# A change to a kernel

A Trainium2 kernel in Tile for eight cores. Each change is traced through the code before it is run; then its result is given, and at the end why.

## The inputs

From the reference program:

~~~python
kernel_name = 'mk_vit_tower_d1_tok_img768_r4_6ebbcb'
~~~

The reference program's inputs, by name, type and shape, before any split over the cores:

~~~text
x: bfloat16 [32, 3, 96, 96]
L0_tok_W: bfloat16 [192, 768]
L0_tok_b: bfloat16 [192]
L0_attn_w_norm1: bfloat16 [192]
L0_attn_W_in: bfloat16 [384, 192]
L0_attn_W_gate: bfloat16 [384, 192]
L0_attn_W_xproj: bfloat16 [128, 384]
L0_attn_W_dt: bfloat16 [384, 96]
L0_attn_b_dt: bfloat16 [384]
L0_attn_A_log: bfloat16 [384, 16]
L0_attn_D_skip: bfloat16 [384]
L0_attn_W_out: bfloat16 [192, 384]
L0_attn_w_ffn_norm: bfloat16 [192]
L0_attn_W_up: bfloat16 [512, 192]
L0_attn_W_gate_ffn: bfloat16 [512, 192]
L0_attn_W_down: bfloat16 [192, 512]
L0_ffn_scale: bfloat16 [192]
L0_ffn_gate_w: bfloat16 [16, 192]
L0_ffn_gate_b: bfloat16 [16]
L0_ffn_w1: bfloat16 [16, 192, 384]
L0_ffn_b1: bfloat16 [16, 384]
L0_ffn_w2: bfloat16 [16, 192, 192]
L0_ffn_b2: bfloat16 [16, 192]
~~~

## The kernel

This version passes the check below.

~~~python
from contextlib import ExitStack
import math
from concourse import mybir
import concourse.bass as bass
from concourse.masks import make_identity
from concourse.libnrt import PhysicalAddress, get_dma_mask_from_physical, logical_to_physical_core_id
BF = mybir.dt.bfloat16
F32 = mybir.dt.float32
A = mybir.AluOpType
F = mybir.ActivationFunctionType
E = mybir.EngineType
NT = 144
SPLIT = ((0, 3), (3, 3), (6, 3), (9, 3), (12, 2), (14, 2))
NDG = 9
ONE2 = 1.0019375085830688
ALPHA = 1.702
CL = 7.0 * ALPHA
SMAX = CL / (1.0 + math.exp(-CL))
LNEXP = "natural_log_exp_and_others"
KK = (96, 98)
def input_shard_spec():
    return {"x": (("core_a", "core_b", "hbm"), None, None, None)}
def kernel(tc, ins, outs):
    nc = tc.nc
    ins = {k: v[tuple(slice(None) for _ in v.shape)] for k, v in ins.items()}
    outs = [v[tuple(slice(None) for _ in v.shape)] for v in outs]
    act = nc.scalar.activation
    vec = nc.vector
    gp = nc.gpsimd
    mm = nc.tensor.matmul
    tr = nc.tensor.transpose
    with ExitStack() as st:
        cp = st.enter_context(tc.sbuf_pool(name="const", bufs=1))
        pp = st.enter_context(tc.psum_pool(name="ps", bufs=1))
        st.enter_context(tc.manual_schedule(engines={E.Activation, E.PE, E.DVE, E.Pool}))
        def S(shape, dt, name):
            return cp.tile(shape, dt, name=name)
        nbk = [0]
        def bank(dt=F32, tag="bk"):
            bufs = 3 if tag == "bk" else 1
            nbk[0] += 1
            return pp.tile([128, 512 if dt == F32 else 1024], dt, name=f"{tag}{nbk[0]}", tag=tag, bufs=bufs)
        x_sb = S([72, 1536], BF, "x_sb")
        xsrc = ins["x"].rearrange("b c (hp py) w -> (b c hp) (py w)", py=16)
        wt_sb = S([128, 2, 768], BF, "wt_sb")
        nc.sync.dma_start(out=wt_sb[0:96], in_=ins["L0_tok_W"].rearrange("(j p) d -> p j d", p=96))
        nc.scalar.dma_start(out=x_sb[:, 0:768], in_=xsrc[:, 0:768])
        nc.sync.dma_start(out=x_sb[:, 768:1536], in_=xsrc[:, 768:1536])
        alog = S([128, 3, 16], BF, "alog")
        nc.sync.dma_start(out=alog[:], in_=ins["L0_attn_A_log"].rearrange("(p j) s -> p j s", j=3))
        wdt = S([128, 3, 96], BF, "wdt")
        nc.scalar.dma_start(out=wdt[:], in_=ins["L0_attn_W_dt"].rearrange("(p j) d -> p j d", j=3))
        wx = S([128, 384], BF, "wx")
        nc.scalar.dma_start(out=wx[:], in_=ins["L0_attn_W_xproj"])
        junk = S([128, 256], BF, "junk")
        xp = S([128, 2, 6, 128], BF, "xp")
        brow = S([128, 192], BF, "brow")
        browc = S([128, 192], BF, "browc")
        bmc = S([128, 1], BF, "bmc")
        nwmb = S([128, 6], BF, "nwmb")
        bdt = S([128, 384], BF, "bdt")
        ident = S([128, 128], BF, "ident")
        vec.memset(junk[:].bitcast(F32), 0.0)
        make_identity(nc, ident[:])
        gp.memset(wt_sb[96:128].bitcast(F32), 0.0)
        vec.memset(xp[64:128].bitcast(F32), 0.0)
        ones = S([128, NT], BF, "ones")
        vec.memset(ones[:], 1.0)
        vec.memset(bdt[:].bitcast(F32), 0.0)
        vec.memset(browc[:].bitcast(F32), 0.0)
        vec.memset(bmc[:], 0.0)
        nc.sync.dma_start(out=brow[0:1, :], in_=ins["L0_tok_b"].unsqueeze(0))
        wga = S([128, 3, 192], BF, "wga")
        nc.sync.dma_start(out=wga[:], in_=ins["L0_attn_W_gate"].rearrange("(p j) d -> p j d", j=3))
        win = S([128, 3, 192], BF, "win")
        nc.sync.dma_start(out=win[:], in_=ins["L0_attn_W_in"].rearrange("(p j) d -> p j d", j=3))
        wn1 = S([96, 2], BF, "wn1")
        nc.sync.dma_start(out=wn1[:], in_=ins["L0_attn_w_norm1"].rearrange("(j p) -> p j", p=96))
        nc.sync.dma_start(out=bdt[0:1, :], in_=ins["L0_attn_b_dt"].unsqueeze(0))
        dsk = S([128, 3], BF, "dsk")
        nc.sync.dma_start(out=dsk[:], in_=ins["L0_attn_D_skip"].rearrange("(p j) -> p j", j=3))
        wout = S([96, 2, 384], BF, "wout")
        nc.sync.dma_start(out=wout[:], in_=ins["L0_attn_W_out"].rearrange("(j p) d -> p j d", p=96))
        wgf = S([128, 4, 192], BF, "wgf")
        nc.sync.dma_start(out=wgf[:], in_=ins["L0_attn_W_gate_ffn"].rearrange("(p j) d -> p j d", j=4))
        wup = S([128, 4, 192], BF, "wup")
        nc.sync.dma_start(out=wup[:], in_=ins["L0_attn_W_up"].rearrange("(p j) d -> p j d", j=4))
        wdn = S([96, 2, 512], BF, "wdn")
        nc.sync.dma_start(out=wdn[:], in_=ins["L0_attn_W_down"].rearrange("(j p) d -> p j d", p=96))
        wfn = S([96, 2], BF, "wfn")
        nc.sync.dma_start(out=wfn[:], in_=ins["L0_attn_w_ffn_norm"].rearrange("(j p) -> p j", p=96))
        scl = S([96, 2], BF, "scl")
        nc.sync.dma_start(out=scl[:], in_=ins["L0_ffn_scale"].rearrange("(j p) -> p j", p=96))
        gw = S([16, 192], BF, "gw")
        nc.sync.dma_start(out=gw[:], in_=ins["L0_ffn_gate_w"])
        b2 = S([128, 192], BF, "b2")
        cst = S([128, 4], F32, "cst")
        for i, v in enumerate((1e-11, 1e-5, 1e-6, 1e-10)):
            vec.memset(cst[:, i:i + 1], v)
        eps_n1, eps_ln, eps_f, eps_t = (cst[:, i:i + 1] for i in range(4))
        bc = S([128, NT], BF, "bc")
        id32 = S([96, 96], F32, "id32")
        vec.memset(bc[:].bitcast(F32), 0.0)
        wT = S([128, NT], BF, "wT")
        wra = S([128, 2, 128], BF, "wra")
        gp.memset(wra[:].bitcast(F32), 0.0)
        repl = S([128, 16, 8], BF, "repl")
        gwT = S([98, 2, 16], BF, "gwT")
        tT = S([98, 2, NT], BF, "tT")
        w1 = S([98, 2, 2, 3072], BF, "w1")
        w2 = S([128, 24, 192], BF, "w2")
        gp.memset(b2[:].bitcast(F32), 0.0)
        gp.memset(gwT[96:98, :, :], 0.0)
        gp.memset(tT[96:98, 1, :], 1.0)
        vec.memset(w1[96:98, 1, 0, :].bitcast(F32), 0.0)
        gp.memset(w1[96:98, 1, 1, :].bitcast(F32), ONE2)
        nc.sync.dma_start(out=b2[0:16, :], in_=ins["L0_ffn_b2"])
        nc.sync.dma_start(out=gwT[96:97, 1, :], in_=ins["L0_ffn_gate_b"].unsqueeze(0))
        for gl in range(2):
            for kk in range(2):
                nc.sync.dma_start(
                    out=w1[0:96, kk, gl, :].rearrange("p (e f) -> p e f", e=16),
                    in_=ins["L0_ffn_w1"][:, kk * 96:(kk + 1) * 96, gl * 192:(gl + 1) * 192].rearrange("e p f -> p e f"),
                )
            nc.sync.dma_start(out=w1[96:97, 1, gl, :].rearrange("p (e f) -> p e f", e=16), in_=ins["L0_ffn_b1"][:, gl * 192:(gl + 1) * 192].unsqueeze(0))
        nc.sync.dma_start(out=w2[:], in_=ins["L0_ffn_w2"].rearrange("e i h -> (e i) h").rearrange("(p k) h -> p k h", k=24))
        at = {}
        for (s0, n) in SPLIT:
            for j in range(3):
                at[(s0, n, j)] = S([128, 2, n, 72], BF, f"a{s0}_{j}")
                gp.memset(at[(s0, n, j)][:].rearrange("p h s (b l) -> p (h s b) l", l=36)[:, :, 0], 0.0)
        gp.tensor_copy(id32[:], ident[0:96, 0:96])
        gp.tensor_copy(repl[:], ident[:, 0:16].unsqueeze(2).to_broadcast([128, 16, 8]))
        dbank = pp.tile([128, 512], F32, name="dbank", tag="dum", bufs=1)
        nwarm = [0]
        def warm(n, cols=256):
            for _ in range(n):
                mm(dbank[:, 0:cols], junk[:, 0:128], junk[:, 0:cols], start=(nwarm[0] == 0), stop=False, skip_group_check=True)
                nwarm[0] += 1
        yp2 = dbank[:, 256:256 + NT]
        def mean(v, l, r):
            mm(dbank[0:72, 400 + v:401 + v], l, r, start=False, stop=False, skip_group_check=True)
        def flat(t):
            return t.rearrange("p a b -> p (a b)")
        def j2(t):
            return t.rearrange("p (j t) -> p j t", j=2)
        def bc2(t):
            return t.unsqueeze(1).to_broadcast([96, 2, NT])
        def js(j):
            return slice(j * NT, (j + 1) * NT)
        def colsum(src, tag="bx"):
            ps = bank(tag=tag)
            for j in range(2):
                mm(ps[0:96, 0:NT], ones[0:96, 0:96], src[:, js(j)], start=(j == 0), stop=(j == 1))
            return ps
        def lnn(ps, scale, bias, nm):
            l = S([96, NT], F32, nm)
            act(l[:], ps[0:96, 0:NT], F.Ln, scale=scale, bias=bias[0:96, :])
            return l
        def prepT(name, src, nj, pin, ncol, kt, rows, st=None, tag="bk"):
            dst = S([rows, ncol, nj * pin], BF, name)
            pb = bank(BF, tag=tag)
            for k in range(ncol):
                for j in range(nj):
                    o = k * nj * pin + j * pin
                    sv = src[:, j, k * kt:(k + 1) * kt] if st is None else src[:, j, k::st]
                    tr(pb[0:kt, o:o + pin], sv, ident[0:pin, 0:pin])
            return dst, pb
        nc.scalar.preload_act_table_set(LNEXP)
        warm(11)
        xT = S([128, 2, 432], BF, "xT")
        wtT = S([128, 2, 3, 192], BF, "wtT")
        xv = x_sb[:].rearrange("q (y w x) -> q y w x", y=16, w=6)
        nwm = S([128, 6], F32, "nwm")
        Am = S([128, 48], F32, "Am")
        def xperm(hf):
            pv = xp[0:72, hf].rearrange("q w (y x) -> q w y x", x=16)
            sv = xv[:, hf * 8:(hf + 1) * 8].rearrange("q y w x -> q w y x")
            vec.tensor_copy(pv, sv)
        def xtr(hf):
            pb = bank(BF, tag=("bx", "y")[hf])
            for w in range(6):
                tr(pb[:, w * 72:(w + 1) * 72], xp[:, hf, w, :], ident[:, 0:72])
            return pb
        wms = bank(tag="aux")
        wbk = [bank(BF), bank(BF)]
        for hf in range(2):
            for c in range(3):
                for j in range(2):
                    k0 = c * 256 + hf * 128
                    o = hf * 3 + c
                    mm(wms[:, o:o + 1], wt_sb[0:96, j, k0:k0 + 128], ones[0:96, 0:1], start=(j == 0), stop=(j == 1))
        def wtr(hf):
            for c in range(3):
                for j in range(2):
                    o = c * 192 + j * 96
                    k0 = c * 256 + hf * 128
                    tr(wbk[hf][:, o:o + 96], wt_sb[:, j, k0:k0 + 128], ident[:, 0:96])
        xperm(0)
        vec.tensor_scalar(nwm[:], wms[:, 0:6], -1.0 / 192, None, A.mult)
        xperm(1)
        act(Am[:], flat(alog[:]), F.Exp)
        vec.tensor_scalar(Am[:], Am[:], -1.0, None, A.mult)
        wtr(0)
        xpb0 = xtr(0)
        wtr(1)
        for c in range(3):
            act(wtT[:, 0, c, :], wbk[0][:, c * 192:(c + 1) * 192], F.Identity, bias=nwm[:, c:c + 1])
        bsm = S([1, 2], F32, "bsm")
        vec.reduce_sum(bsm[:, 0:1], brow[0:1, :], axis=mybir.AxisListType.X)
        vec.tensor_copy(xT[:, 0, :], xpb0[:, 0:432])
        vec.tensor_tensor(wtT[:, 1], wbk[1][:, 0:576].rearrange("p (c h) -> p c h", c=3), nwm[:, 3:6].unsqueeze(2).to_broadcast([128, 3, 192]), A.add)
        vec.tensor_scalar(bsm[:, 1:2], bsm[:, 0:1], -1.0 / 192, None, A.mult)
        vec.tensor_scalar(browc[0:1, :], brow[0:1, :], bsm[:, 1:2], None, A.add)
        xpb1 = xtr(1)
        act(xT[:, 1, :], xpb1[:, 0:432], F.Copy)
        wgaT, pbg = prepT("wgaT", wga, 3, 128, 2, 96, 96, tag="hc2")
        act(flat(wgaT[:]), pbg[0:96, 0:768], F.Copy)
        act(nwmb[:], nwm[:], F.Copy)
        act(bmc[0:1, :], bsm[:, 1:2], F.Copy)
        hps = bank()
        for hf in range(2):
            xr = xT[:, hf, :].rearrange("p (v c q) -> p c q v", v=2, c=3)
            for c in range(3):
                for j in range(2):
                    mm(hps[0:96, js(j)], wtT[:, hf, c, j * 96:(j + 1) * 96], xr[:, c], start=(hf == 0 and c == 0 and j == 0), stop=False, skip_group_check=True)
        for j in range(2):
            mm(hps[0:96, js(j)], browc[:, j * 96:(j + 1) * 96], ones[:], start=False, stop=True, skip_group_check=True)
        dg = S([128, NDG, 3, 128], BF, "dg")
        ddg = S([128, 3, 128], BF, "ddg")
        DV = ((8, 2), (8, 1), (8, 0), (7, 2))
        def diag(s, j):
            c = j * 16 + s
            if (s, j) in DV:
                vec.tensor_scalar(dg[:, s, j, :], ident[:], Am[:, c:c + 1], None, A.mult)
            else:
                gp.tensor_tensor(dg[:, s, j, :], ident[:], Am[:, c:c + 1].to_broadcast([128, 128]), A.mult)
        diag(*DV[3])
        diag(*DV[2])
        diag(*DV[1])
        diag(*DV[0])
        sq = S([96, 2 * NT], BF, "sq")
        act(sq[:], hps[0:96, 0:288], F.Square)
        wdtT, pbd = prepT("wdtT", wdt, 3, 128, 1, 96, 96, tag="bx")
        wxT = S([128, 3, 32], BF, "wxT")
        pbx = bank(BF, tag="aux")
        for k in range(3):
            tr(pbx[:, k * 128:(k + 1) * 128], wx[:, k::3], ident[:])
        vec.tensor_copy(wdtT[:, 0, :], pbd[0:96, 0:384])
        vec.tensor_copy(wxT[:], pbx[:, 0:384].rearrange("p (k r) -> p k r", k=3)[:, :, 96:128])
        vps = colsum(sq[:], "bk")
        hcw = S([96, 2 * NT], F32, "hcw")
        for j in range(2):
            vec.tensor_scalar(hcw[:, js(j)], hps[0:96, js(j)], wn1[:, j:j + 1], None, A.mult)
        winT, pbi = prepT("winT", win, 3, 128, 2, 96, 96, tag="y")
        vec.tensor_copy(flat(winT[:]), pbi[0:96, 0:768])
        pms = []
        def pmat(k):
            pm = bank(tag=("aux", "bk", "hc2")[k])
            mm(pm[:, 0:384], wx[0:96, k::3], wdtT[:, 0, :], start=True, stop=True)
            pms.append(pm)
        mT = S([128, 3, 384], BF, "mT")
        ln1 = lnn(vps, (1 + 1e-6) / 192, eps_n1, "ln1")
        rn = S([96, NT], F32, "rn")
        act(rn[:], ln1[:], F.Exp, scale=-0.5)
        nc.scalar.preload_act_table(F.Sigmoid)
        for k in range(3):
            pmat(k)
        warm(6)
        hn = S([96, 2 * NT], BF, "hn")
        vec.tensor_tensor(j2(hn[:]), j2(hcw[:]), bc2(rn[:]), A.mult)
        hc = S([96, 2 * NT], F32, "hc")
        vec.tensor_copy(mT[:, 1, :], pms[1][:, 0:384])
        vec.tensor_copy(mT[:, 2, :], pms[2][:, 0:384])
        vsb = S([96, NT], F32, "vsb")
        ru = S([96, NT], F32, "ru")
        gps = bank(tag="bx")
        zps = bank(tag="y")
        for (ps, w) in ((gps, wgaT), (zps, winT)):
            for j in range(3):
                for k in range(2):
                    mm(ps[:, js(j)], w[:, k, j * 128:(j + 1) * 128], hn[:, js(k)], start=(k == 0), stop=(k == 1))
        sg = (S([128, NT], F32, "sg0"), S([128, 288], F32, "sg1"))
        z = S([128, 432], BF, "z")
        jparts = (slice(0, NT), slice(NT, 3 * NT))
        for sl, t in zip(jparts, sg):
            act(t[:], gps[:, sl], F.Sigmoid)
        act(mT[:, 0, :], pms[0][:, 0:384], F.Copy)
        nc.scalar.preload_act_table_set(LNEXP)
        def mkddg(j):
            vec.tensor_scalar(ddg[:, j, :], ident[:], dsk[:, j:j + 1], None, A.mult)
        mkddg(0)
        mkddg(1)
        vec.tensor_tensor(z[:, jparts[0]], zps[:, jparts[0]], sg[0][:], A.mult)
        vec.tensor_tensor(z[:, jparts[1]], zps[:, jparts[1]], sg[1][:], A.mult)
        vec.tensor_copy(vsb[:], vps[0:96, 0:NT])
        vec.tensor_copy(hc[:], hps[0:96, 0:288])
        for s in range(NDG):
            for j in range(3):
                if (s, j) not in DV:
                    diag(s, j)
        warm(4)
        dps0 = bank(tag="bx")
        dps12 = bank(tag="hc2")
        dps = (dps0[:, 0:NT], dps12[:, 0:NT], dps12[:, NT:2 * NT])
        def mdps(k, j):
            mm(dps[j], mT[:, k, j * 128:(j + 1) * 128], z[:, js(k)], start=False, stop=(k == 2), skip_group_check=True)
        for j in range(3):
            mm(dps[j], bdt[:, j::3], ones[:], start=(j < 2), stop=False, skip_group_check=True)
        for j in range(3):
            mdps(0, j)
        for j in range(3):
            mdps(1, j)
            mdps(2, j)
        bbp = bank(tag="y")
        for i in range(3):
            for k in range(3):
                mm(bbp[:, js(i)], wxT[:, k, i:i + 1].to_broadcast([128, 128]), z[:, js(k)], start=(k == 0), stop=(k == 2))
        xps = bank(tag="aux")
        for k in range(3):
            mm(xps[0:32, 0:NT], wxT[:, k, :], z[:, js(k)], start=(k == 0), stop=(k == 2))
        btp = bank()
        for h in range(2):
            for k in range(3):
                mm(btp[0:72, h * 16:(h + 1) * 16], z[:, k * NT + h * 72:k * NT + (h + 1) * 72], wxT[:, k, 0:16], start=(k == 0), stop=(k == 2))
        bt = S([72, 2, 16], F32, "bt")
        Bd = S([72, 2, 16, 72], BF, "Bd")
        def mkbd(s0, n):
            gp.tensor_tensor(
                Bd[:, :, s0:s0 + n, :],
                ident[0:72, 0:72].unsqueeze(1).unsqueeze(1).to_broadcast([72, 2, n, 72]),
                bt[:, :, s0:s0 + n].unsqueeze(3).to_broadcast([72, 2, n, 72]),
                A.mult,
            )
        def mkbda(s):
            for h in range(2):
                act(Bd[:, h, s, :], ident[0:72, 0:72], F.Copy, scale=bt[:, h, s:s + 1])
        dmn = S([128, 432], F32, "dmn")
        del_ = S([128, 432], F32, "del_")
        dt = S([128, 432], BF, "dt")
        dtz = S([128, 432], BF, "dtz")
        Bb = S([128, 2, 3, 72], BF, "Bb")
        Cb = S([128, 2, 16, 72], BF, "Cb")
        vec.tensor_scalar(dmn[:, jparts[0]], dps[0], 30.0, None, A.min)
        vec.tensor_scalar(dmn[:, jparts[1]], dps12[:, 0:288], 30.0, None, A.min)
        def bcast(lo, k):
            pb = bank()
            for i in range(k):
                mm(pb[:, js(i)], ident[:, lo + i:lo + i + 1].to_broadcast([128, 128]), bc[:], start=True, stop=True)
            dst = Cb[:, :, lo - 16:lo - 16 + k, :].rearrange("p h s t -> p s h t")
            act(dst, pb[:, 0:k * NT].rearrange("p (s h t) -> p s h t", s=k, h=2), F.Copy)
        mkddg(2)
        s0_, s1_ = jparts
        act(dmn[:, s0_], dmn[:, s0_], F.Exp)
        act(del_[:, s0_], dmn[:, s0_], F.Ln, bias=1.0)
        act(dmn[:, s1_], dmn[:, s1_], F.Exp)
        act(bc[0:32, :], xps[0:32, 0:NT], F.Copy)
        act(del_[:, s1_], dmn[:, s1_], F.Ln, bias=1.0)
        act(Bb[:].rearrange("p h s t -> p s h t"), bbp[:, 0:432].rearrange("p (s h t) -> p s h t", s=3, h=2), F.Copy)
        yps = bank(tag="y")
        ydst = (yps[:, 0:NT], yps[:, NT:2 * NT], yp2)
        vec.tensor_tensor(dt[:, s0_], dps[0], del_[:, s0_], A.max)
        vec.tensor_copy(flat(bt[:]), btp[0:72, 0:32])
        vec.tensor_tensor(dtz[:, s0_], dt[:, s0_], z[:, s0_], A.mult)
        vec.tensor_tensor(dt[:, s1_], dps12[:, 0:288], del_[:, s1_], A.max)
        chunks = [(s0, n, j) for (s0, n) in SPLIT for j in range(3)]
        def exps(c):
            s0, n, j = c
            if s0 < NDG:
                pb = bank()
                pv = pb[:, 0:n * NT].rearrange("p (h s t) -> p h s t", h=2, s=n)
                for i in range(n):
                    mm(pv[:, :, i, :], dg[:, s0 + i, j, :], dt[:, js(j)].rearrange("p (h t) -> p h t", h=2), start=True, stop=True)
                act(at[c][:].rearrange("p h s (b l) -> p (h s b) l", l=36)[:, :, 1:36], pb[:, 0:n * NT].rearrange("p (q l) -> p q l", l=36)[:, :, 1:36], F.Exp)
            else:
                dv = dt[:, js(j)].rearrange("p (h b l) -> p h b l", h=2, l=36)[:, :, :, 1:36]
                for s in range(n):
                    av = at[c][:, :, s, :].rearrange("p h (b l) -> p h b l", l=36)[:, :, :, 1:36]
                    act(av, dv, F.Exp, scale=Am[:, j * 16 + s0 + s:j * 16 + s0 + s + 1])
        bx, hs = {}, {}
        dtT = S([72, 2, 384], BF, "dtT")
        def f4(t):
            return t.rearrange("p h s t -> p (h s t)")
        def mkdtT():
            pb = bank(BF)
            for j in range(3):
                for h in range(2):
                    tr(pb[0:72, h * 384 + j * 128:h * 384 + (j + 1) * 128], dtz[:, j * NT + h * 72:j * NT + (h + 1) * 72], ident[:])
            act(flat(dtT[:]), pb[0:72, 0:768], F.Copy)
        def mkbx(c, eng):
            s0, n, j = c
            t = S([128, 2, n, 72], BF, f"bx{s0}_{j}")
            dv = dtz[:, js(j)].rearrange("p (h t) -> p h t", h=2).unsqueeze(2).to_broadcast([128, 2, n, 72])
            eng.tensor_tensor(t[:], dv, Bb[:, :, s0:s0 + n, :], A.mult)
            bx[c] = f4(t[:])
        def pebx(i):
            s0, n, j = c = C[i]
            pb = bank(tag="bx" if i % 2 else ("hc2" if i < 12 else "bk"))
            for h in range(2):
                mm(pb[:, h * n * 72:(h + 1) * n * 72], dtT[:, h, j * 128:(j + 1) * 128], Bd[:, h, s0:s0 + n, :].rearrange("p s t -> p (s t)"), start=True, stop=True)
            bx[c] = pb[:, 0:n * NT]
        def scan(c):
            s0, n, j = c
            hs[c] = S([128, 2, n, 72], BF, f"hs{s0}_{j}")
            vec.tensor_tensor_scan(f4(hs[c][:]), f4(at[c][:]), bx[c], 0.0, A.mult, A.add)
        def mkhc(c, eng, h=slice(0, 2)):
            s0, n, j = c
            eng.tensor_tensor(hs[c][:, h], hs[c][:, h], Cb[:, h, s0:s0 + n, :], A.mult)
        def ymm(c):
            s0, n, j = c
            for s in range(n):
                mm(ydst[j].rearrange("p (h t) -> p h t", h=2), ident[:], hs[c][:, :, s, :], start=False, stop=(s0 + s == 15), skip_group_check=True)
        def nbc(t, i):
            return t[:, i:i + 1].to_broadcast([128, 96])
        def acc2(out, l, r, start=False, stop=False):
            mm(out, l, r, start=start, stop=stop, skip_group_check=True)
        u3 = S([96, 2 * NT], F32, "u3")
        def uchain():
            gp.tensor_tensor(j2(u3[:]), j2(hc[:]), bc2(ru[:]), A.mult)
        preps = {}
        cs = bank(tag="aux")
        nws = S([128, 7], F32, "nws")
        nwsb = S([128, 7], BF, "nwsb")
        def prep(i):
            if i == 0:
                for k in range(3):
                    for j in range(2):
                        mm(cs[:, k:k + 1], wout[:, j, k::3], ones[0:96, 0:1], start=(j == 0), stop=(j == 1))
                for k in range(4):
                    for j in range(2):
                        mm(cs[:, 3 + k:4 + k], wdn[:, j, k::4], ones[0:96, 0:1], start=(j == 0), stop=(j == 1))
                act(nws[:], cs[:, 0:7], F.Copy, scale=-1.0 / 192)
                act(nwsb[:], cs[:, 0:7], F.Copy, scale=-1.0 / 192)
            elif i == 1:
                preps["woutT"], pb = prepT("woutT", wout, 2, 96, 3, 128, 128, st=3)
                act(flat(preps["woutT"][:]), pb[:, 0:576], F.Copy)
            elif i == 2:
                preps["wgfT"], pb = prepT("wgfT", wgf, 4, 128, 2, 96, 96)
                act(flat(preps["wgfT"][:]), pb[0:96, 0:1024], F.Copy)
            elif i == 3:
                preps["wupT"], pb = prepT("wupT", wup, 4, 128, 2, 96, 96)
                preps["wupP"] = pb
            elif i == 4:
                preps["wdnT"], pb = prepT("wdnT", wdn, 2, 96, 4, 128, 128, st=4)
                for k in range(4):
                    vec.tensor_scalar(preps["wdnT"][:, k, :], pb[:, k * 192:(k + 1) * 192], nws[:, 3 + k:4 + k], None, A.add)
            elif i == 5:
                pb = bank(BF)
                for k in range(2):
                    tr(pb[0:96, k * 16:(k + 1) * 16], gw[:, k * 96:(k + 1) * 96], ident[0:16, 0:16])
                vec.tensor_copy(flat(gwT[0:96]), pb[0:96, 0:32])
        C = chunks
        warm(4)
        exps(C[0])
        warm(2)
        mkbx(C[0], vec)
        vec.tensor_tensor(dtz[:, s1_], dt[:, s1_], z[:, s1_], A.mult)
        mkbx(C[1], vec)
        scan(C[0])
        exps(C[1])
        exps(C[2])
        bcast(16, 3)
        mkdtT()
        exps(C[3])
        warm(8)
        mkbd(3, 3)
        mkbx(C[2], gp)
        mkbd(9, 3)
        mkbd(12, 4)
        pebx(3)
        pebx(4)
        bcasts = {0: (19, 3), 2: (22, 3), 4: (25, 3), 6: (28, 2), 8: (30, 2)}
        prep_at = {8: 0, 13: 1, 14: 2, 16: 3}
        dve_hc = (0, 14, 16, 17)
        pend = []
        def open_post(q):
            if q == 0:
                acc2(ops[0:96, 0:288], id32[:], u3[:], start=True)
            else:
                acc2(H2, id32[:], v3[:], start=True)
        def xmean(v):
            for hf in range(2):
                for c in range(3):
                    o = v * 216 + c * 72
                    mean(v, xT[:, hf, o:o + 72], nwmb[:, hf * 3 + c:hf * 3 + c + 1])
            mean(v, ones[:, 0:72], bmc[:])
        nC = len(C)
        for i, c in enumerate(C):
            if i > 0:
                scan(c)
            if i in (0, 1, 2):
                mkbda(6 + i)
            if i == 2:
                for j in range(3):
                    mm(ydst[j], ddg[:, j, :], z[:, js(j)], start=(j == 0), stop=False, skip_group_check=True)
            if i >= 1:
                if i - 1 == nC - 2:
                    pend.append((i + 3, i - 1))
                elif i - 1 in dve_hc:
                    mkhc(C[i - 1], vec)
                    pend.append((i + 1, i - 1))
                else:
                    mkhc(C[i - 1], gp)
                    pend.append((i + 3, i - 1))
            if i + 2 < nC and i + 2 > 4:
                pebx(i + 2)
            if i in bcasts:
                bcast(*bcasts[i])
            if i + 4 < nC:
                exps(C[i + 4])
            if i == 6:
                l2 = S([96, NT], F32, "ln2")
                act(l2[:], vsb[:], F.Ln, scale=1.0 / 192, bias=eps_ln[0:96, :])
                act(ru[:], l2[:], F.Exp, scale=-0.5)
            if i == 9:
                uchain()
            for q in [q for q in pend if q[0] <= i]:
                ymm(C[q[1]])
                pend.remove(q)
            if i in prep_at:
                prep(prep_at[i])
            if i == 12:
                ops = bank(tag="aux")
                open_post(0)
            if i in (7, 10):
                xmean((7, 10).index(i))
            warm((1, 1, 1, 1, 1, 1, 1, 1, 1, 1, 1, 0, 0, 0, 0, 0, 0, 0)[i])
        mkhc(C[-2], vec)
        mkhc(C[-1], vec)
        hc2p = bank(tag="hc2")
        H2 = hc2p[0:96, 0:288]
        v3 = S([96, 2 * NT], F32, "v3")
        vec.tensor_tensor(v3[:], u3[:], hc[:], A.add)
        ybv = [S([128, NT], BF, f"yb{j}") for j in range(3)]
        for q in pend:
            ymm(C[q[1]])
        act(ybv[1][:], ydst[1], F.Copy)
        act(ybv[0][:], ydst[0], F.Copy)
        ymm(C[-1])
        vec.tensor_copy(ybv[2][:], yp2)
        def wup_evac(k):
            act(preps["wupT"][:, k, :], preps["wupP"][0:96, k * 512:(k + 1) * 512], F.Copy)
        wup_evac(0)
        prep(4)
        woutT, wgfT, wupT, wdnT = (preps[k] for k in ("woutT", "wgfT", "wupT", "wdnT"))
        def yout(k):
            for j in range(2):
                acc2(ops[0:96, js(j)], woutT[:, k, j * 96:(j + 1) * 96], ybv[k][:], stop=(k == 2))
        def yout2(k):
            for j in range(2):
                acc2(hc2p[0:96, js(j)], woutT[:, k, j * 96:(j + 1) * 96], ybv[k][:])
                acc2(hc2p[0:96, js(j)], nbc(nwsb, k), ybv[k][:])
            for v in range(2):
                mean(v, ybv[k][:, v::2], nwsb[:, k:k + 1])
        yout(1)
        yout(0)
        yout(2)
        open_post(2)
        sq1 = S([96, 2 * NT], BF, "sq1")
        act(sq1[:], ops[0:96, 0:288], F.Square)
        wup_evac(1)
        xw1 = S([96, 2 * NT], F32, "xw1")
        for j in range(2):
            vec.tensor_scalar(xw1[:, js(j)], ops[0:96, js(j)], wfn[:, j:j + 1], None, A.mult)
        fps = colsum(sq1[:])
        yout2(0)
        yout2(1)
        ln3 = lnn(fps, 1.0 / 192, eps_f, "ln3")
        rf = S([96, NT], F32, "rf")
        act(rf[:], ln3[:], F.Exp, scale=-0.5)
        nc.scalar.preload_act_table(F.Silu)
        hf_ = S([96, 2 * NT], BF, "hf_")
        vec.tensor_tensor(j2(hf_[:]), j2(xw1[:]), bc2(rf[:]), A.mult)
        yout2(2)
        prep(5)
        ff = S([128, 4, NT], BF, "ff")
        fbk = {}
        for half in range(2):
            for (nm, w, tag) in (("g", wgfT, "bk"), ("u", wupT, ("bk", "aux")[half])):
                fbk[nm, half] = bank(tag=tag)
        for nm, w in (("g", wgfT), ("u", wupT)):
            for half in range(2):
                for i in range(2):
                    m0 = (half * 2 + i) * 128
                    for k in range(2):
                        mm(fbk[nm, half][:, js(i)], w[:, k, m0:m0 + 128], hf_[:, js(k)], start=(k == 0), stop=(k == 1))
        gs = [S([128, 288], BF, f"gs{half}") for half in range(2)]
        for half in range(2):
            act(gs[half][:], fbk["g", half][:, 0:288], F.Silu)
        vec.tensor_tensor(flat(ff[:, 0:2, :]), fbk["u", 0][:, 0:288], gs[0][:], A.mult)
        for i in range(2):
            vec.tensor_tensor(ff[:, 2 + i, :], fbk["u", 1][:, js(i)], gs[1][:, js(i)], A.mult)
        nc.scalar.preload_act_table_set(LNEXP)
        for k in range(4):
            for j in range(2):
                acc2(hc2p[0:96, js(j)], wdnT[:, k, j * 96:(j + 1) * 96], ff[:, k, :], stop=(k == 3))
        for k in range(4):
            for v in range(2):
                mean(v, ff[:, k, v::2], nwsb[:, 3 + k:4 + k])
        sq2 = S([96, 2 * NT], BF, "sq2")
        act(sq2[:], H2, F.Square)
        hcw2 = S([96, 2 * NT], F32, "hcw2")
        for j in range(2):
            vec.tensor_scalar(hcw2[:, js(j)], hc2p[0:96, js(j)], scl[:, j:j + 1], None, A.mult)
        h2s = S([96, 2 * NT], F32, "h2s")
        vec.tensor_copy(h2s[:], H2)
        v2 = colsum(sq2[:])
        ln4 = lnn(v2, (1 + 1e-5) / 192, eps_t, "ln4")
        rt = S([96, NT], F32, "rt")
        act(rt[:], ln4[:], F.Exp, scale=-0.5)
        ln5 = lnn(v2, 1.0 / 192, eps_ln, "ln5")
        ru2 = S([96, NT], F32, "ru2")
        act(ru2[:], ln5[:], F.Exp, scale=-0.5)
        nc.scalar.preload_act_table(F.Silu)
        for j in range(2):
            vec.tensor_tensor(tT[0:96, j, :], hcw2[:, js(j)], rt[:], A.mult)
        res = S([96, 2 * NT], F32, "res")
        gp.tensor_tensor(j2(res[:]), j2(h2s[:]), bc2(ru2[:]), A.mult)
        gp.tensor_tensor(res[:], res[:], h2s[:], A.add)
        mneg = S([72, 2], F32, "mneg")
        warm(8)
        ag, SL = {}, {}
        sv_, lv_ = {}, {}
        TG = ("bk", "bk", "bk", "bx", "hc2", "aux")
        POOL_G = (1, 2, 4, 5)
        ubk = {}
        def upmm(g, gl, km):
            if (g, gl) not in ubk:
                ubk[g, gl] = bank(tag=TG[(2 * g + gl) % 6])
            ps = ubk[g, gl]
            for i, (m, k) in enumerate(km):
                mm(ps[:, js(m)], w1[0:KK[k], k, gl, g * 3 + m::24], tT[0:KK[k], k, :], start=(k == 0 and m == 0), stop=(k == 1), skip_group_check=True)
        MK = [(m, k) for m in range(3) for k in range(2)]
        KM = [(m, k) for k in range(2) for m in range(3)]
        upmm(0, 0, KM)
        lps = bank(tag="aux")
        for hf in range(2):
            for k in range(2):
                mm(lps[0:72, hf * 16:(hf + 1) * 16], tT[0:KK[k], k, hf * 72:(hf + 1) * 72], gwT[0:KK[k], k, :], start=(k == 0), stop=(k == 1))
        vec.tensor_scalar(mneg[:], dbank[0:72, 400:402], -1.0, None, A.mult)
        lg = S([72, 2, 16], F32, "lg")
        vec.tensor_copy(flat(lg[:]), lps[0:72, 0:32])
        m8 = S([72, 2, 8], F32, "m8")
        for hf in range(2):
            vec.max(out=m8[:, hf, :], in_=lg[:, hf, :])
        dd = S([72, 2, 16], F32, "dd")
        vec.tensor_tensor(dd[:], lg[:], m8[:, :, 0:1].to_broadcast([72, 2, 16]), A.subtract)
        th = S([72, 2, 16], F32, "th")
        act(th[:], dd[:], F.Tanh, scale=0.5)
        mk = S([72, 2, 16], F32, "mk")
        vec.tensor_tensor(mk[:], lg[:], m8[:, :, 3:4].to_broadcast([72, 2, 16]), A.is_ge)
        nu = S([72, 2, 16], F32, "nu")
        vec.scalar_tensor_tensor(nu[:], th[:], 1.0, mk[:], A.add, A.mult)
        de = S([72, 2, 16], F32, "de")
        vec.tensor_scalar(de[:], th[:], -1.0, 1.0, A.mult, A.add)
        vec.reciprocal(de[:], de[:])
        vec.tensor_tensor(nu[:], nu[:], de[:], A.mult)
        sm = S([72, 2], F32, "sm")
        vec.reduce_sum(sm[:], nu[:], axis=mybir.AxisListType.X)
        vec.reciprocal(sm[:], sm[:])
        vec.tensor_tensor(wra[0:72, :, 0:16], nu[:], sm[:].unsqueeze(2).to_broadcast([72, 2, 16]), A.mult)
        def up(g, parts=(0, 1)):
            for gl in parts:
                if (g, gl) != (0, 0):
                    upmm(g, gl, MK)
                ps = ubk[g, gl]
                if gl == 0:
                    sv_[g] = S([128, 432], BF, f"sl{g}")
                    act(sv_[g][:], ps[:, 0:432], F.Silu, scale=ALPHA)
                else:
                    lv_[g] = S([128, 432], BF, f"lc{g}")
                    act(lv_[g][:], ps[:, 0:432], F.Copy, scale=1.0 / ALPHA)
        def clipl(g):
            vec.tensor_scalar(lv_[g][:], lv_[g][:], 8.0 / ALPHA, -6.0 / ALPHA, A.min, A.max)
        def glu(g):
            SL[g] = S([128, 432], BF, f"SL{g}")
            if g in POOL_G:
                vec.tensor_scalar(sv_[g][:], sv_[g][:], SMAX, None, A.min)
                gp.tensor_tensor(SL[g][:], sv_[g][:], lv_[g][:], A.mult)
            else:
                vec.scalar_tensor_tensor(SL[g][:], sv_[g][:], SMAX, lv_[g][:], A.min, A.mult)
        wbs = S([128, NT], BF, "wbs")
        def agm(g, eng=vec):
            ag[g] = S([128, 3, NT], BF, f"ag{g}")
            eng.tensor_tensor(ag[g][:], SL[g][:].rearrange("p (m t) -> p m t", m=3), wbs[:].unsqueeze(1).to_broadcast([128, 3, NT]), A.mult)
        def down(g):
            for j in range(2):
                for m in range(3):
                    acc2(acc[j][0:96, 0:NT], w2[:, g * 3 + m, j * 96:(j + 1) * 96], ag[g][:, m, :], stop=(g == 5 and m == 2))
        up(0)
        up(1)
        up(2)
        up(3)
        wTp = bank(tag="y")
        for hf in range(2):
            mm(wTp[:, hf * 72:(hf + 1) * 72], wra[:, hf, :], ident[:, 0:72], start=True, stop=True)
        up(4, (0,))
        clipl(0)
        clipl(1)
        glu(0)
        vec.tensor_copy(wT[:], wTp[:, 0:NT])
        glu(1)
        clipl(2)
        glu(2)
        acc = {}
        def openacc(j, tag):
            acc[j] = bank(tag=tag)
            acc2(acc[j][0:96, 0:NT], b2[:, j * 96:(j + 1) * 96], wT[:], start=True)
        up(4, (1,))
        mm(dbank[:, 0:NT], flat(repl[:]), wT[:], start=False, stop=False, skip_group_check=True)
        clipl(3)
        vec.tensor_copy(wbs[:], dbank[:, 0:NT])
        openacc(0, "y")
        for g in range(5, 8):
            up(g)
        agm(0)
        glu(3)
        clipl(4)
        glu(4)
        agm(1)
        clipl(5)
        glu(5)
        agm(2)
        clipl(6)
        agm(3)
        glu(6)
        clipl(7)
        agm(4)
        agm(5, gp)
        agm(6)
        glu(7)
        agm(7)
        openacc(1, "hc2")
        for g in (0, 1, 2, 3, 4, 6, 5):
            down(g)
        fin = S([96, 2, NT], BF, "fin")
        for j in range(2):
            vec.tensor_tensor(fin[:, j, :], acc[j][0:96, 0:NT], res[:, js(j)], A.add)
        opb = [bank(), bank()]
        for m in range(3):
            for hf in range(2):
                mm(opb[hf][0:72, 0:192], ag[7][:, m, hf::2], w2[:, 21 + m, :], start=(m == 0), stop=False, skip_group_check=True)
        for hf in range(2):
            for j in range(2):
                mm(opb[hf][0:72, j * 96:(j + 1) * 96], fin[:, j, hf::2], ident[0:96, 0:96], start=False, stop=(j == 1), skip_group_check=True)
        mine = S([72, 384], BF, "mine")
        act(mine[:, 0:192], opb[0][0:72, 0:192], F.Identity, bias=mneg[:, 0:1])
        vec.tensor_scalar(mine[:, 192:384], opb[1][0:72, 0:192], mneg[:, 1:2], None, A.add)
        PC = ((0, 24), (24, 48), (48, 72))
        every = S([72, 8, 384], BF, "every")
        def phys(lg, node):
            return logical_to_physical_core_id(lg, node, trn_type="TRN2")
        ev = [every[lo:hi] for (lo, hi) in PC]
        with tc.collective(replica_groups=[list(range(8))], shared_outs=[every[:]], sems=len(PC)) as cc:
            for arm in tc.SwitchCoreId([E.Pool], n=256):
                r = arm.logical % 8
                base = arm.logical - r
                dst = phys(base, arm.node_id_4)
                masks = [get_dma_mask_from_physical(phys(base + q, arm.node_id_4), dst) for q in range(8)]
                pa = PhysicalAddress.from_phys(dst, node_id=arm.node_id_4)
                if r:
                    gp.memset(every[:].bitcast(F32), 0.0)
                for h, (lo, hi) in enumerate(PC):
                    cc.remote_dma(ev[h][:, r, :], mine[lo:hi, :], remote_sem=cc.sems[h], pid=pa.pnc, routing_id=pa.rid, dma_engine_mask=masks[r])
                if r == 0:
                    for h in range(len(PC)):
                        cc.wait_inc(cc.sems[h], sum(m.bit_count() for m in masks), acquire=[ev[h]])
        odst = outs[0].rearrange("b n h -> (b n h)").rearrange("(r p f) -> p r f", r=8, p=72)
        for h, (lo, hi) in enumerate(PC):
            (nc.sync, nc.scalar, nc.sync)[h].dma_start(out=odst[lo:hi], in_=ev[h])
~~~

## The check

Each version is built for the chip and then run in the instruction-level simulator with its race detector on. The run must end, and the outputs must be finite and agree with the reference within bounds. A version can fail by a data race, a semaphore race, a deadlock, NaN or inf, wrong values, a read of memory that it has not written, or a refusal by the build. The simulator fills memory that was never written with NaN and refuses most reads of bytes that still belong to an earlier tile. Tile gives a tile its slot at its first write; tiles of one tag take their slots in the order in which the code first writes them, while other ready work may be reordered; a deadlock over slots is found when the kernel is built.

## Change 1, to the kernel above

~~~diff
--- before.py
+++ after.py
@@ -93,7 +93,8 @@
         nc.sync.dma_start(out=scl[:], in_=ins["L0_ffn_scale"].rearrange("(j p) -> p j", p=96))
         gw = S([16, 192], BF, "gw")
         nc.sync.dma_start(out=gw[:], in_=ins["L0_ffn_gate_w"])
-        b2 = S([128, 192], BF, "b2")
+        b2 = S([128, 256], BF, "b2")
+        fold = S([128, 64], BF, "fold")
         cst = S([128, 4], F32, "cst")
         for i, v in enumerate((1e-11, 1e-5, 1e-6, 1e-10)):
             vec.memset(cst[:, i:i + 1], v)
@@ -114,7 +115,7 @@
         gp.memset(tT[96:98, 1, :], 1.0)
         vec.memset(w1[96:98, 1, 0, :].bitcast(F32), 0.0)
         gp.memset(w1[96:98, 1, 1, :].bitcast(F32), ONE2)
-        nc.sync.dma_start(out=b2[0:16, :], in_=ins["L0_ffn_b2"])
+        nc.sync.dma_start(out=b2[0:16, 0:192], in_=ins["L0_ffn_b2"])
         nc.sync.dma_start(out=gwT[96:97, 1, :], in_=ins["L0_ffn_gate_b"].unsqueeze(0))
         for gl in range(2):
             for kk in range(2):
@@ -130,6 +131,7 @@
                 at[(s0, n, j)] = S([128, 2, n, 72], BF, f"a{s0}_{j}")
                 gp.memset(at[(s0, n, j)][:].rearrange("p h s (b l) -> p (h s b) l", l=36)[:, :, 0], 0.0)
         gp.tensor_copy(id32[:], ident[0:96, 0:96])
+        gp.tensor_tensor(fold[:], ident[:, 0:64], ident[:, 64:128], A.add)
         gp.tensor_copy(repl[:], ident[:, 0:16].unsqueeze(2).to_broadcast([128, 16, 8]))
         dbank = pp.tile([128, 512], F32, name="dbank", tag="dum", bufs=1)
         nwarm = [0]
@@ -616,13 +618,14 @@
             vec.tensor_tensor(tT[0:96, j, :], hcw2[:, js(j)], rt[:], A.mult)
         res = S([96, 2 * NT], F32, "res")
         gp.tensor_tensor(j2(res[:]), j2(h2s[:]), bc2(ru2[:]), A.mult)
-        gp.tensor_tensor(res[:], res[:], h2s[:], A.add)
+        resb = S([96, 2 * NT], BF, "resb")
+        gp.tensor_tensor(resb[:], res[:], h2s[:], A.add)
         mneg = S([72, 2], F32, "mneg")
         warm(8)
         ag, SL = {}, {}
         sv_, lv_ = {}, {}
         TG = ("bk", "bk", "bk", "bx", "hc2", "aux")
-        POOL_G = (1, 2, 4, 5)
+        POOL_G = (0, 1, 2, 4, 5)
         ubk = {}
         def upmm(g, gl, km):
             if (g, gl) not in ubk:
@@ -632,6 +635,27 @@
                 mm(ps[:, js(m)], w1[0:KK[k], k, gl, g * 3 + m::24], tT[0:KK[k], k, :], start=(k == 0 and m == 0), stop=(k == 1), skip_group_check=True)
         MK = [(m, k) for m in range(3) for k in range(2)]
         KM = [(m, k) for k in range(2) for m in range(3)]
+        def up(g, parts=(0, 1)):
+            for gl in parts:
+                if (g, gl) != (0, 0):
+                    upmm(g, gl, MK)
+                ps = ubk[g, gl]
+                if gl == 0:
+                    sv_[g] = S([128, 432], BF, f"sl{g}")
+                    act(sv_[g][:], ps[:, 0:432], F.Silu, scale=ALPHA)
+                else:
+                    lv_[g] = S([128, 432], BF, f"lc{g}")
+                    act(lv_[g][:], ps[:, 0:432], F.Copy, scale=1.0 / ALPHA)
+        def clipl(g):
+            vec.tensor_scalar(lv_[g][:], lv_[g][:], 8.0 / ALPHA, -6.0 / ALPHA, A.min, A.max)
+        def glu(g):
+            SL[g] = S([128, 432], BF, f"SL{g}")
+            if g == 7:
+                vec.scalar_tensor_tensor(SL[g][:], sv_[g][:], SMAX, lv_[g][:], A.min, A.mult)
+            else:
+                (gp if g in POOL_G else vec).tensor_tensor(SL[g][:], sv_[g][:], lv_[g][:], A.mult)
+        def mins(g):
+            vec.tensor_scalar(sv_[g][:], sv_[g][:], SMAX, None, A.min)
         upmm(0, 0, KM)
         lps = bank(tag="aux")
         for hf in range(2):
@@ -649,45 +673,42 @@
         act(th[:], dd[:], F.Tanh, scale=0.5)
         mk = S([72, 2, 16], F32, "mk")
         vec.tensor_tensor(mk[:], lg[:], m8[:, :, 3:4].to_broadcast([72, 2, 16]), A.is_ge)
+        up(0)
         nu = S([72, 2, 16], F32, "nu")
         vec.scalar_tensor_tensor(nu[:], th[:], 1.0, mk[:], A.add, A.mult)
         de = S([72, 2, 16], F32, "de")
         vec.tensor_scalar(de[:], th[:], -1.0, 1.0, A.mult, A.add)
         vec.reciprocal(de[:], de[:])
+        mins(0)
         vec.tensor_tensor(nu[:], nu[:], de[:], A.mult)
         sm = S([72, 2], F32, "sm")
         vec.reduce_sum(sm[:], nu[:], axis=mybir.AxisListType.X)
+        clipl(0)
         vec.reciprocal(sm[:], sm[:])
         vec.tensor_tensor(wra[0:72, :, 0:16], nu[:], sm[:].unsqueeze(2).to_broadcast([72, 2, 16]), A.mult)
-        def up(g, parts=(0, 1)):
-            for gl in parts:
-                if (g, gl) != (0, 0):
-                    upmm(g, gl, MK)
-                ps = ubk[g, gl]
-                if gl == 0:
-                    sv_[g] = S([128, 432], BF, f"sl{g}")
-                    act(sv_[g][:], ps[:, 0:432], F.Silu, scale=ALPHA)
-                else:
-                    lv_[g] = S([128, 432], BF, f"lc{g}")
-                    act(lv_[g][:], ps[:, 0:432], F.Copy, scale=1.0 / ALPHA)
-        def clipl(g):
-            vec.tensor_scalar(lv_[g][:], lv_[g][:], 8.0 / ALPHA, -6.0 / ALPHA, A.min, A.max)
-        def glu(g):
-            SL[g] = S([128, 432], BF, f"SL{g}")
-            if g in POOL_G:
-                vec.tensor_scalar(sv_[g][:], sv_[g][:], SMAX, None, A.min)
-                gp.tensor_tensor(SL[g][:], sv_[g][:], lv_[g][:], A.mult)
-            else:
-                vec.scalar_tensor_tensor(SL[g][:], sv_[g][:], SMAX, lv_[g][:], A.min, A.mult)
         wbs = S([128, NT], BF, "wbs")
         def agm(g, eng=vec):
             ag[g] = S([128, 3, NT], BF, f"ag{g}")
             eng.tensor_tensor(ag[g][:], SL[g][:].rearrange("p (m t) -> p m t", m=3), wbs[:].unsqueeze(1).to_broadcast([128, 3, NT]), A.mult)
+        def c64(t, b, w, l, stop=False):
+            acc2(acc[t][b * 64:(b + 1) * 64, 0:NT], w, l, stop=stop)
+        odd = []
         def down(g):
-            for j in range(2):
-                for m in range(3):
-                    acc2(acc[j][0:96, 0:NT], w2[:, g * 3 + m, j * 96:(j + 1) * 96], ag[g][:, m, :], stop=(g == 5 and m == 2))
-        up(0)
+            for m in range(3):
+                for b in range(2):
+                    c64(0, b, w2[:, g * 3 + m, b * 64:(b + 1) * 64], ag[g][:, m, :], stop=(g == 5 and m == 2))
+            odd.extend((g, m) for m in range(3))
+            while len(odd) >= 2 or (odd and g == 5):
+                q, m = odd.pop(0)
+                b = nd[0] % 2
+                nd[0] += 1
+                c64(1, b, w2[:, q * 3 + m, 128:192], ag[q][:, m, :], stop=(nd[0] >= 20))
+                if odd:
+                    q, m = odd.pop(0)
+                    b = nd[0] % 2
+                    nd[0] += 1
+                    c64(1, b, w2[:, q * 3 + m, 128:192], ag[q][:, m, :], stop=(nd[0] >= 20))
+        nd = [0]
         up(1)
         up(2)
         up(3)
@@ -695,54 +716,63 @@
         for hf in range(2):
             mm(wTp[:, hf * 72:(hf + 1) * 72], wra[:, hf, :], ident[:, 0:72], start=True, stop=True)
         up(4, (0,))
-        clipl(0)
+        glu(0)
+        mins(1)
         clipl(1)
-        glu(0)
+        glu(1)
         vec.tensor_copy(wT[:], wTp[:, 0:NT])
-        glu(1)
+        mins(2)
         clipl(2)
         glu(2)
         acc = {}
         def openacc(j, tag):
             acc[j] = bank(tag=tag)
-            acc2(acc[j][0:96, 0:NT], b2[:, j * 96:(j + 1) * 96], wT[:], start=True)
+            acc2(acc[j][:, 0:NT], b2[:, j * 128:(j + 1) * 128], wT[:], start=True)
+        mm(dbank[:, 0:NT], flat(repl[:]), wT[:], start=False, stop=False, skip_group_check=True)
         up(4, (1,))
-        mm(dbank[:, 0:NT], flat(repl[:]), wT[:], start=False, stop=False, skip_group_check=True)
-        clipl(3)
         vec.tensor_copy(wbs[:], dbank[:, 0:NT])
         openacc(0, "y")
-        for g in range(5, 8):
-            up(g)
+        up(5)
+        up(6)
+        up(7, (1, 0))
+        mins(3)
+        clipl(3)
         agm(0)
         glu(3)
+        mins(4)
         clipl(4)
         glu(4)
         agm(1)
+        mins(5)
         clipl(5)
         glu(5)
+        agm(3)
         agm(2)
+        mins(6)
         clipl(6)
-        agm(3)
+        agm(4)
+        agm(5, gp)
         glu(6)
         clipl(7)
-        agm(4)
-        agm(5, gp)
         agm(6)
         glu(7)
         agm(7)
         openacc(1, "hc2")
-        for g in (0, 1, 2, 3, 4, 6, 5):
+        opb = [bank(), bank()]
+        for hf in range(2):
+            for j in range(2):
+                mm(opb[hf][0:72, j * 96:(j + 1) * 96], resb[:, j * NT + hf:(j + 1) * NT:2], ident[0:96, 0:96], start=(j == 0), stop=False, skip_group_check=True)
+        for g in (0, 1, 3, 2, 4, 6, 5):
             down(g)
-        fin = S([96, 2, NT], BF, "fin")
-        for j in range(2):
-            vec.tensor_tensor(fin[:, j, :], acc[j][0:96, 0:NT], res[:, js(j)], A.add)
-        opb = [bank(), bank()]
+        fin = S([128, 2, NT], BF, "fin")
+        vec.tensor_copy(fin[:, 0, :], acc[0][:, 0:NT])
+        act(fin[:, 1, :], acc[1][:, 0:NT], F.Copy)
         for m in range(3):
             for hf in range(2):
-                mm(opb[hf][0:72, 0:192], ag[7][:, m, hf::2], w2[:, 21 + m, :], start=(m == 0), stop=False, skip_group_check=True)
+                mm(opb[hf][0:72, 0:192], ag[7][:, m, hf::2], w2[:, 21 + m, :], start=False, stop=False, skip_group_check=True)
         for hf in range(2):
-            for j in range(2):
-                mm(opb[hf][0:72, j * 96:(j + 1) * 96], fin[:, j, hf::2], ident[0:96, 0:96], start=False, stop=(j == 1), skip_group_check=True)
+            mm(opb[hf][0:72, 0:128], fin[:, 0, hf::2], ident[:], start=False, stop=False, skip_group_check=True)
+            mm(opb[hf][0:72, 128:192], fin[:, 1, hf::2], fold[:], start=False, stop=True, skip_group_check=True)
         mine = S([72, 384], BF, "mine")
         act(mine[:, 0:192], opb[0][0:72, 0:192], F.Identity, bias=mneg[:, 0:1])
         vec.tensor_scalar(mine[:, 192:384], opb[1][0:72, 0:192], mneg[:, 1:2], None, A.add)
~~~

### Trace

**1. The hunks in order.**
- `b2` grows to [128,256] and `fold` [128,64] is new. The `b2` DMA is narrowed to columns 0:192.
- `fold` is written on Pool from two halves of `ident`.
- `resb` (BF) takes the second `res` add. `POOL_G` gains 0.
- `up`, `clipl` and `glu` move earlier, and `mins` is new. `up(0)`, `mins(0)` and `clipl(0)` go inside the routing chain.
- `down` is rewritten with 64-row outputs (`c64`, `odd`, `nd`).
- The DVE order changes, `openacc` writes 128 rows, the `repl` matmul moves before `up(4, (1,))`, and `up(7, (1, 0))` reverses its halves.
- `opb` is opened early with `resb`. `fin` becomes [128,2,NT], and the final matmuls use `ident[:]` and `fold`.

**2. b2 and fold.** Who writes `b2` columns 192:256? `gp.memset(b2[:].bitcast(F32), 0.0)` covers the whole tile, 128 words per row, and the DMA then fills rows 0:16, columns 0:192. `openacc(1)` reads columns 128:256, all written. `fold` reads `ident`, which `make_identity` wrote much earlier, and Tile tracks that dependency. Its inputs are SBUF bf16 on the same partitions, legal for Pool. The result is fold[p,c] = 1 for p = c or p = c+64. Growth is 128 + 128 + 576 bytes per partition, with `fin` unchanged at 576. The large tiles include w1 24576, the 32 GLU tiles 27648, `at` and `hs` 13824 each, and the total stays under the limit.

**3. resb.** `gp.tensor_tensor(resb[:], res[:], h2s[:], A.add)` reads two fp32 SBUF tiles and writes bf16. `res` is no longer read later, because the old `fin` add is gone. The operand `resb[:, j * NT + hf:(j + 1) * NT:2]` gives, at j=1, hf=1, indices 145 to 287 by 2, which is 72 columns inside 288. K=96 matches `ident[0:96, 0:96]`.

**4. Routing chain and up(0): can it block?** PE order is upmm(0,0), lps, upmm(0,1). The last takes tag `bk`: its order there is v2, (0,0), (0,1), so it takes the slot of an earlier FFN bank whose readers precede. ACT order is `th`, silu 0, copy 0. DVE issues `dd` before `th` is needed. `nu` then needs `th`, `mins(0)` needs silu 0, and `clipl(0)` needs copy 0. None of those ACT instructions waits for a later DVE one. No cycle.

**5. Pool tags for up.** TG indices are g1: 2,3; g2: 4,5; g3: 0,1; g4: 2,3; g5: 4,5; g6: 0,1; g7: 2,3. `up(7, (1, 0))` first writes (7,1) in `bx` after (4,1), then (7,0) in `bk` after (6,1). Each earlier tile is released by its own ACT read, which sits earlier in ACT order. lps in `aux` is freed by the `lg` copy before (2,1) needs it. wTp in `y` is freed by the `wT` copy before `openacc(0, "y")`. `openacc(1, "hc2")` follows (5,0), read by a silu.

Could the moved `repl` matmul block? It needs `wT`. DVE reaches the copy after `mins(1)` and `clipl(1)`, which need only up(1), and wTp, all earlier on PE. It closes. `dbank[:, 0:NT]` still holds the zero sums of `warm` with bits set, so start=False adds onto zero. The `mneg` read of columns 400:402 comes earlier, and Tile serialises that bank.

**6. GLU completeness.** mins runs for 0,1,2,3,4,5,6, and group 7 uses the fused `SMAX` form. clipl runs for 0 to 7. Each glu follows its mins and clipl. `SL` is written by Pool for 0,1,2,4,5 and by DVE for 3,6,7. agm order is 0,1,3,2,4,5 (Pool),6,7, each after its glu. agm(0) now reads a Pool-written SL0, a tracked dependency. `wbs` is written before agm(0). Pool's queue runs glu 0,1,2,4,5, agm 5 and never waits for a DVE instruction that waits on a later Pool one: agm(2) on DVE needs Pool's glu(2), which needs only `mins(2)` and `clipl(2)`.

**7. openacc and c64.** acc[0] rows 0:128 hold hidden 0 to 127. acc[1] rows 0:64 hold hidden 128 to 191 and rows 64:128 start from zero b2 columns. start=True with M=128 clears the bits of the bank in all four quadrants and sets them over 144 columns. `c64(0, b, ...)` uses weights of 64 columns and output rows b*64. Start partitions 0 and 64 are legal column tiles, K=128 stays one row tile, and the Trainium skill's TensorE page allows outputs at such partitions. Its PSUM page permits different column tiles in one bank on disjoint partitions, while the collision concerns different row tiles. No c64 has start, so no bits are lost.

**8. The odd loop by hand.** g=0: three entries, two consumed (b=0,1), one left. g=1: four entries, all consumed. g=3: one left. g=2: zero. g=4: one left. g=6: zero, with nd=18. g=5: three entries; the pair takes nd 19 and 20, then the `g == 5` clause takes the last, nd 21. Total 21 = 7 groups × 3. Stop falls on nd=20 (b=1) and nd=21 (b=0), the last write of each half. Acc[0] stops for both b at g=5, m=2, which is last. `q, m` rebinding happens after the `for m` loop and the generator, so no index is spoiled. `nd` and `acc` exist before the first call.

**9. opb opened early.** bk order ends (6,0), (6,1), (7,0), opb[0], opb[1]. The two opb tiles take slots freed by ACT reads of group 6, not by anything after them. j=0 with start clears quadrants 0 to 2 of the bank. j=1 at columns 96:192 finds clear bits and overwrites. The `ag[7]` matmuls over 192 columns then find every bit set and add. Starts in opb[0] and opb[1] are in separate banks. Group 7 is thus added directly and is rightly absent from `down`.

**10. Final fold.** `fin[:, 0, :]` is read from acc[0] by DVE and `fin[:, 1, :]` from acc[1] by ACT: different banks, both after the last PE write. `fin[:, 0, hf::2]` is 128×72, times ident gives columns 0:128. `fin[:, 1, hf::2]` times `fold` gives 64 columns, row c plus row c+64, placed at 128:192, exactly the missing hidden units. All operands are bf16. Is the rounding a danger? Before, the sum was rounded once to bf16. Now residual, acc[0] and the two halves of acc[1] are rounded separately and summed in fp32, still errors of bf16 size relative to each term. `mine` is bf16 too. The mean `mneg` is unaffected.

**11. Weighing.** No fault was found. The riskiest new access is the accumulation into `acc[t][b * 64:(b + 1) * 64, 0:NT]`. It is closed by `acc2(acc[j][:, 0:NT], ..., start=True)`, which opens all 128 rows. A small doubt remains over the builder's handling of the 64-column tile and over the extra bf16 rounding. The forecast is a pass.

Verdict before the run: it passes the check (chance of passing: 90 in 100).

### Result

The version passed the check.

## Why change 1 passed

A near version read memory that it had not written, or went out of bounds:

~~~text
concourse.bass_interp.WorkerFailure: Worker process crashed during simulation: 1 (exit code 1), 2 (exit code 1), 3 (exit code 1), 4 (exit code 1), 5 (exit code 1), 6 (exit code 1), 7 (exit code 1), 8 (exit code 1)
Worker 1 raised RuntimeError: Attempt to read data for psum tensor y80_1143 (id: 81) accessed memory that's potentially conflicting with
- y77_1107 (line 42, id: 78)
(The other workers' errors are in this exception's `raised`, and on stderr.)
~~~

From that version to this one (the hunks that bear on the fault; 7 others are left out):

~~~diff
--- before.py
+++ after.py
@@ -94,5 +94,6 @@
         gw = S([16, 192], BF, "gw")
         nc.sync.dma_start(out=gw[:], in_=ins["L0_ffn_gate_w"])
-        b2 = S([128, 192], BF, "b2")
+        b2 = S([128, 256], BF, "b2")
+        fold = S([128, 64], BF, "fold")
         cst = S([128, 4], F32, "cst")
         for i, v in enumerate((1e-11, 1e-5, 1e-6, 1e-10)):
@@ -655,41 +680,34 @@
         vec.tensor_scalar(de[:], th[:], -1.0, 1.0, A.mult, A.add)
         vec.reciprocal(de[:], de[:])
+        mins(0)
         vec.tensor_tensor(nu[:], nu[:], de[:], A.mult)
         sm = S([72, 2], F32, "sm")
         vec.reduce_sum(sm[:], nu[:], axis=mybir.AxisListType.X)
+        clipl(0)
         vec.reciprocal(sm[:], sm[:])
         vec.tensor_tensor(wra[0:72, :, 0:16], nu[:], sm[:].unsqueeze(2).to_broadcast([72, 2, 16]), A.mult)
-        def up(g, parts=(0, 1)):
-            for gl in parts:
-                if (g, gl) != (0, 0):
-                    upmm(g, gl, MK)
-                ps = ubk[g, gl]
-                if gl == 0:
-                    sv_[g] = S([128, 432], BF, f"sl{g}")
-                    act(sv_[g][:], ps[:, 0:432], F.Silu, scale=ALPHA)
-                else:
-                    lv_[g] = S([128, 432], BF, f"lc{g}")
-                    act(lv_[g][:], ps[:, 0:432], F.Copy, scale=1.0 / ALPHA)
-        def clipl(g):
-            vec.tensor_scalar(lv_[g][:], lv_[g][:], 8.0 / ALPHA, -6.0 / ALPHA, A.min, A.max)
-        def glu(g):
-            SL[g] = S([128, 432], BF, f"SL{g}")
-            if g in POOL_G:
-                vec.tensor_scalar(sv_[g][:], sv_[g][:], SMAX, None, A.min)
-                gp.tensor_tensor(SL[g][:], sv_[g][:], lv_[g][:], A.mult)
-            else:
-                vec.scalar_tensor_tensor(SL[g][:], sv_[g][:], SMAX, lv_[g][:], A.min, A.mult)
         wbs = S([128, NT], BF, "wbs")
         def agm(g, eng=vec):
             ag[g] = S([128, 3, NT], BF, f"ag{g}")
             eng.tensor_tensor(ag[g][:], SL[g][:].rearrange("p (m t) -> p m t", m=3), wbs[:].unsqueeze(1).to_broadcast([128, 3, NT]), A.mult)
+        def c64(t, b, w, l, stop=False):
+            acc2(acc[t][b * 64:(b + 1) * 64, 0:NT], w, l, stop=stop)
+        odd = []
         def down(g):
             for m in range(3):
                 for b in range(2):
-                    acc2(acc[0][b * 64:b * 64 + 64, 0:NT], w2[:, g * 3 + m, b * 64:(b + 1) * 64], ag[g][:, m, :], stop=(g == 5 and m == 2))
-            for m in range(3):
-                b = (g + m) % 2
-                acc2(acc[1][b * 64:b * 64 + 64, 0:NT], w2[:, g * 3 + m, 128:192], ag[g][:, m, :], stop=(g == 5 and m == 2))
-        up(0)
+                    c64(0, b, w2[:, g * 3 + m, b * 64:(b + 1) * 64], ag[g][:, m, :], stop=(g == 5 and m == 2))
+            odd.extend((g, m) for m in range(3))
+            while len(odd) >= 2 or (odd and g == 5):
+                q, m = odd.pop(0)
+                b = nd[0] % 2
+                nd[0] += 1
+                c64(1, b, w2[:, q * 3 + m, 128:192], ag[q][:, m, :], stop=(nd[0] >= 20))
+                if odd:
+                    q, m = odd.pop(0)
+                    b = nd[0] % 2
+                    nd[0] += 1
+                    c64(1, b, w2[:, q * 3 + m, 128:192], ag[q][:, m, :], stop=(nd[0] >= 20))
+        nd = [0]
         up(1)
         up(2)
@@ -709,42 +728,50 @@
         def openacc(j, tag):
             acc[j] = bank(tag=tag)
-            acc2(acc[j][0:96, 0:NT], b2[:, j * 96:(j + 1) * 96], wT[:], start=True)
+            acc2(acc[j][:, 0:NT], b2[:, j * 128:(j + 1) * 128], wT[:], start=True)
+        mm(dbank[:, 0:NT], flat(repl[:]), wT[:], start=False, stop=False, skip_group_check=True)
         up(4, (1,))
-        mm(dbank[:, 0:NT], flat(repl[:]), wT[:], start=False, stop=False, skip_group_check=True)
-        clipl(3)
         vec.tensor_copy(wbs[:], dbank[:, 0:NT])
         openacc(0, "y")
-        for g in range(5, 8):
-            up(g)
+        up(5)
+        up(6)
+        up(7, (1, 0))
+        mins(3)
+        clipl(3)
         agm(0)
         glu(3)
+        mins(4)
         clipl(4)
         glu(4)
         agm(1)
+        mins(5)
         clipl(5)
         glu(5)
+        agm(3)
         agm(2)
+        mins(6)
         clipl(6)
-        agm(3)
+        agm(4)
+        agm(5, gp)
         glu(6)
         clipl(7)
-        agm(4)
-        agm(5, gp)
         agm(6)
         glu(7)
         agm(7)
         openacc(1, "hc2")
-        for g in (0, 1, 2, 3, 4, 6, 5):
+        opb = [bank(), bank()]
+        for hf in range(2):
+            for j in range(2):
+                mm(opb[hf][0:72, j * 96:(j + 1) * 96], resb[:, j * NT + hf:(j + 1) * NT:2], ident[0:96, 0:96], start=(j == 0), stop=False, skip_group_check=True)
+        for g in (0, 1, 3, 2, 4, 6, 5):
             down(g)
-        fin = S([96, 2, NT], BF, "fin")
-        for j in range(2):
-            vec.tensor_tensor(fin[:, j, :], acc[j][0:96, 0:NT], res[:, js(j)], A.add)
-        opb = [bank(), bank()]
+        fin = S([128, 2, NT], BF, "fin")
+        vec.tensor_copy(fin[:, 0, :], acc[0][:, 0:NT])
+        act(fin[:, 1, :], acc[1][:, 0:NT], F.Copy)
         for m in range(3):
             for hf in range(2):
-                mm(opb[hf][0:72, 0:192], ag[7][:, m, hf::2], w2[:, 21 + m, :], start=(m == 0), stop=False, skip_group_check=True)
+                mm(opb[hf][0:72, 0:192], ag[7][:, m, hf::2], w2[:, 21 + m, :], start=False, stop=False, skip_group_check=True)
         for hf in range(2):
-            for j in range(2):
-                mm(opb[hf][0:72, j * 96:(j + 1) * 96], fin[:, j, hf::2], ident[0:96, 0:96], start=False, stop=(j == 1), skip_group_check=True)
+            mm(opb[hf][0:72, 0:128], fin[:, 0, hf::2], ident[:], start=False, stop=False, skip_group_check=True)
+            mm(opb[hf][0:72, 128:192], fin[:, 1, hf::2], fold[:], start=False, stop=True, skip_group_check=True)
         mine = S([72, 384], BF, "mine")
         act(mine[:, 0:192], opb[0][0:72, 0:192], F.Identity, bias=mneg[:, 0:1])
~~~

The easiest place to break was the new output height of the accumulators. `c64` adds into `acc[t][b * 64:(b + 1) * 64, 0:NT]`, so b = 1 reaches rows 64:128, always with `start=False`. The line that keeps this right is `acc2(acc[j][:, 0:NT], b2[:, j * 128:(j + 1) * 128], wT[:], start=True)`. It writes all 128 rows first, using the widened and zeroed `b2`.

The near version had the same 64-row writes into `acc[0]` but opened only `acc[j][0:96, 0:NT]`. Counting `bank()` calls, wTp is y77, group 4's two halves are 78 and 79, and `acc[0]` is y80. The slot of tag `y` passed from wTp to `acc[0]`, and rows 96:128 still belonged to wTp. Only a b = 1 accumulation touches those rows of `acc[0]`, so the first one there is the read in the message: "Attempt to read data for psum tensor y80_1143" against y77_1107. That version's `fin` read only rows 0:96, so it was not the culprit.

The rule about another tile's bytes is the checker's. The PSUM page adds that a matmul without `first_mm` adds where the bit is set, and that `first_mm` clears the bits only in the quadrants it writes. The passing kernel before the change used rows 0:96 for both opening and adding.

The trace in hindsight. The forecast was right. Step 7 decided it: the opening covers four quadrants before any `c64`, and step 11 names the same access and line. One false step, number 4: "its order there is v2, (0,0), (0,1)". `colsum` defaults to `tag="bx"`, so v2 is not in `bk`; the two tiles before (0,1) there are u0 and (0,0), and (0,1) takes the slot of the second gate bank, freed by its Silu. The conclusion stands. The recount of `nd` gives 18 after group 6 and 21 at the end, as step 8 says. The pass settles step 11's two doubts within the simulator: the 64-column outputs build, and the extra bf16 rounding stays in bounds. The chip was not run.

To carry over. When accumulating matmuls are re-split to reach more PSUM partitions, check that the `start=True` matmul of that tile covers every row they add to, since the slot's earlier tile may own the rest.
